# GpSimd start-up sequence: constant fills of the value tile and zero-padding of the two down-projection weight tiles

A Trainium2 kernel in raw Bass, reviewed for correctness before it was run.

## The reference

~~~python
import numpy as np
import jax
import jax.numpy as jnp
def _softmax(x, axis=-1):
    return jax.nn.softmax(x, axis=axis)
def _gelu(x):
    return jax.nn.gelu(x, approximate=True)
def _silu(x):
    return jax.nn.silu(x)
def _sigmoid(x):
    return jax.nn.sigmoid(x)
def _layernorm(x, axis=-1, eps=1e-05):
    m = jnp.mean(x, axis=axis, keepdims=True)
    v = jnp.var(x, axis=axis, keepdims=True)
    return (x - m) / jnp.sqrt(v + eps)
def _scatter_add(tgt, idx, src, axis=0):
    return tgt.at[idx].add(src)
def _segment_sum(src, seg, n):
    return jax.ops.segment_sum(src, seg, n)
kernel_name = 'mk_prb_d1_jaxref_r8_edf36e'
def setup_inputs(seed: int=0):
    np.random.seed(seed)
    _w = jnp.asarray
    def _L0_attn_setup():
        import jax, jax.numpy as jnp
        import numpy as np
        import math
        NUM_HEADS = 16
        def rotate_half(x):
            x1 = x[..., ::2]
            x2 = x[..., 1::2]
            return jnp.concatenate([-x2, x1], axis=-1)
        def rope_sin_cos(T, D):
            inv_freq = 1.0 / 10000.0 ** (jnp.arange(0, D, 2, dtype=jnp.float32) / D)
            pos = jnp.arange(T, dtype=jnp.float32)
            freqs = pos[:, None] * inv_freq[None, :]
            emb = jnp.concatenate([freqs, freqs], axis=-1)
            return (jnp.sin(emb)[None, None, :, :], jnp.cos(emb)[None, None, :, :])
        key = jax.random.key(seed)
        k1, k2, k3, k4, k5 = jax.random.split(key, 5)
        B, T, C = (2, 256, 128)
        s = 1.0 / math.sqrt(C)
        return {'x': jax.random.normal(k1, (B, T, C), dtype=jnp.float32), 'Wqkv': jax.random.normal(k2, (C, 3 * C), dtype=jnp.float32) * s, 'bqkv': jnp.zeros((3 * C,), dtype=jnp.float32), 'Wout': jax.random.normal(k3, (C, C), dtype=jnp.float32) * s, 'bout': jnp.zeros((C,), dtype=jnp.float32)}
    _L0_attn_in = _L0_attn_setup()
    def _L0_ffn_setup():
        import jax, jax.numpy as jnp
        import numpy as np
        B, S, D = (2, 256, 128)
        I = 64
        E = 16
        TOP_K = 2
        def _mlp(x, wg, wu, wd):
            return jnp.einsum('bsi,id->bsd', jax.nn.silu(x @ wg) * (x @ wu), wd)
        key = jax.random.key(seed)
        ks = jax.random.split(key, 10)
        sc_d = 1.0 / np.sqrt(D)
        sc_i = 1.0 / np.sqrt(I)
        return {'x': jax.random.normal(ks[0], (B, S, D), dtype=jnp.float32), 'gate_w': jax.random.normal(ks[1], (D, E), dtype=jnp.float32) * sc_d, 'gate_b': jnp.zeros((E,), dtype=jnp.float32), 'shared_wg': jax.random.normal(ks[2], (D, I), dtype=jnp.float32) * sc_d, 'shared_wu': jax.random.normal(ks[3], (D, I), dtype=jnp.float32) * sc_d, 'shared_wd': jax.random.normal(ks[4], (I, D), dtype=jnp.float32) * sc_i, 'experts_wg': jax.random.normal(ks[5], (E, D, I), dtype=jnp.float32) * sc_d, 'experts_wu': jax.random.normal(ks[6], (E, D, I), dtype=jnp.float32) * sc_d, 'experts_wd': jax.random.normal(ks[7], (E, I, D), dtype=jnp.float32) * sc_i}
    _L0_ffn_in = _L0_ffn_setup()
    _d = {'L0_attn_x': _L0_attn_in['x'], 'L0_attn_Wqkv': _L0_attn_in['Wqkv'], 'L0_attn_bqkv': _L0_attn_in['bqkv'], 'L0_attn_Wout': _L0_attn_in['Wout'], 'L0_attn_bout': _L0_attn_in['bout'], 'L0_ffn_gate_w': _L0_ffn_in['gate_w'], 'L0_ffn_gate_b': _L0_ffn_in['gate_b'], 'L0_ffn_shared_wg': _L0_ffn_in['shared_wg'], 'L0_ffn_shared_wu': _L0_ffn_in['shared_wu'], 'L0_ffn_shared_wd': _L0_ffn_in['shared_wd'], 'L0_ffn_experts_wg': _L0_ffn_in['experts_wg'], 'L0_ffn_experts_wu': _L0_ffn_in['experts_wu'], 'L0_ffn_experts_wd': _L0_ffn_in['experts_wd']}
    _x0 = _d['L0_attn_x']
    _d['L0_attn_x'] = jax.random.normal(jax.random.fold_in(jax.random.key(seed), 1), (8, 256, 128), dtype=_x0.dtype)
    del _x0
    return _d
def reference(L0_attn_x, L0_attn_Wqkv, L0_attn_bqkv, L0_attn_Wout, L0_attn_bout, L0_ffn_gate_w, L0_ffn_gate_b, L0_ffn_shared_wg, L0_ffn_shared_wu, L0_ffn_shared_wd, L0_ffn_experts_wg, L0_ffn_experts_wu, L0_ffn_experts_wd):
    def _L0_attn_ref(x, Wqkv, bqkv, Wout, bout):
        import jax, jax.numpy as jnp
        import numpy as np
        import math
        NUM_HEADS = 16
        def rotate_half(x):
            x1 = x[..., ::2]
            x2 = x[..., 1::2]
            return jnp.concatenate([-x2, x1], axis=-1)
        def rope_sin_cos(T, D):
            inv_freq = 1.0 / 10000.0 ** (jnp.arange(0, D, 2, dtype=jnp.float32) / D)
            pos = jnp.arange(T, dtype=jnp.float32)
            freqs = pos[:, None] * inv_freq[None, :]
            emb = jnp.concatenate([freqs, freqs], axis=-1)
            return (jnp.sin(emb)[None, None, :, :], jnp.cos(emb)[None, None, :, :])
        B, T, C = x.shape
        H = NUM_HEADS
        D = C // H
        qkv = x @ Wqkv + bqkv
        qkv = qkv.reshape(B, T, 3, H, D).transpose(2, 0, 3, 1, 4)
        q, k, v = (qkv[0], qkv[1], qkv[2])
        sin, cos = rope_sin_cos(T, D)
        q = q * cos + rotate_half(q) * sin
        k = k * cos + rotate_half(k) * sin
        scores = jnp.einsum('bhtd,bhsd->bhts', q, k) / math.sqrt(D)
        probs = jax.nn.softmax(scores, axis=-1)
        attn = jnp.einsum('bhts,bhsd->bhtd', probs, v)
        attn = attn.transpose(0, 2, 1, 3).reshape(B, T, C)
        return attn @ Wout + bout
    def _L0_ffn_ref(x, gate_w, gate_b, shared_wg, shared_wu, shared_wd, experts_wg, experts_wu, experts_wd):
        import jax, jax.numpy as jnp
        import numpy as np
        B, S, D = (2, 256, 128)
        I = 64
        E = 16
        TOP_K = 2
        def _mlp(x, wg, wu, wd):
            return jnp.einsum('bsi,id->bsd', jax.nn.silu(x @ wg) * (x @ wu), wd)
        router_logits = jax.nn.sigmoid(x @ gate_w + gate_b)
        expert_values, expert_indices = jax.lax.top_k(router_logits, k=TOP_K)
        expert_values = expert_values / jnp.sum(expert_values, axis=-1, keepdims=True)
        hg = jnp.einsum('bsd,edi->bsei', x, experts_wg)
        hu = jnp.einsum('bsd,edi->bsei', x, experts_wu)
        all_outputs = jnp.einsum('bsei,eid->bsed', jax.nn.silu(hg) * hu, experts_wd)
        selected = jnp.take_along_axis(all_outputs, expert_indices[..., None], axis=2)
        expert_weighted = jnp.sum(expert_values[..., None] * selected, axis=2)
        return x + _mlp(x, shared_wg, shared_wu, shared_wd) + expert_weighted
    x = L0_attn_x
    xn = _layernorm(x, axis=-1)
    x = x + _L0_attn_ref(xn, L0_attn_Wqkv, L0_attn_bqkv, L0_attn_Wout, L0_attn_bout) + _L0_ffn_ref(xn, L0_ffn_gate_w, L0_ffn_gate_b, L0_ffn_shared_wg, L0_ffn_shared_wu, L0_ffn_shared_wd, L0_ffn_experts_wg, L0_ffn_experts_wu, L0_ffn_experts_wd)
    return x
_drawn_inputs = setup_inputs
def setup_inputs(seed=0):
    import zlib
    import numpy as np
    out = dict(_drawn_inputs(seed))
    spreads = {'L0_attn_bqkv': (0.0, 0.1), 'L0_attn_bout': (0.0, 0.1), 'L0_ffn_gate_b': (0.0, 0.1)}
    factors = {}
    for name, (base, spread) in spreads.items():
        noise = np.random.default_rng([zlib.crc32(name.encode()), seed]).standard_normal(out[name].shape)
        drawn = base * np.exp(spread * noise) if base else spread * noise
        out[name] = jnp.asarray(drawn.astype(out[name].dtype))
    for name, factor in factors.items():
        out[name] = (out[name] * factor).astype(out[name].dtype)
    return out
~~~

## The kernel before

This version failed with a data race:

~~~text
RaceCondition: Serialization hazard (Pool instruction with Q7 core 4 writing SBUF partitions 64-79 then Pool instruction with Q7 core 0 writing SBUF partitions 64-79): the earlier instruction is Pool instruction #12 and engine Pool is only synchronized with Pool instructions through #10 when the current instruction issues; two Q7 cores both reading, or both writing, the same 16 SBUF partitions at the same time can corrupt data and hang the Pool engine (seen on trn2 hardware). Make the Pool engine wait for the earlier instruction's completion before it issues the current one.
Earlier instruction:
I-3792 :  PL Memset out=[dt.float32@vx_set+280:[[4096, 128], [512, 8], [32, 8], [1, 8]]] mode=Const constant=1065353216  update:S[vx_const]++1
Current instruction:
I-3793 :  PL Memset out=[dt.float32@wd_even_set+139264:[[2176, 64], [1, 2176]]] mode=Const constant=0 
~~~

Parts that the change does not touch are left out, as marked.

~~~python
import numpy as np
import concourse.bass as bass
from concourse import mybir
from contextlib import ExitStack
B, T, C, H, D = 8, 256, 128, 16, 8
E, I, TOPK = 16, 64, 2
P = 128
GB = 2
G = B // GB
GT = GB * T
NTB = GT // P
NT = G * NTB
SB = T // P
NQ = 4
QB = H // NQ
NBLK = B * QB
LEAD = 4
NX = E + 1
PRODUCTS = ((0, 0), (1, 0), (2, 0), (0, 1), (1, 1), (0, 2))
RUNS = (((0, 3, 0), (3, 2, 0), (5, 1, 0)), ((0, 3, 0), (3, 2, 1), (5, 1, 2)))
WRITES = sum(len(runs) for runs in RUNS)
TERMS = len(PRODUCTS)
PARTS = 3
KROWS = TERMS * D
MROW = 2 * KROWS
MROWS = 2 * PARTS
KALL = MROW + MROWS
SCALE = float(D) ** -0.5
EPS = 1e-5
QT = 4
QUADS = 12
TILES = QT * QUADS
SLOTS = TILES * P
ALLQ = G + QUADS
RING = 3
OUTS = 3
SPLIT_STAGES = 5
PART_STAGES = (1, 3, 4)
FIRST, LAST = -LEAD, NBLK + 1
FIRST_SHARED, FIRST_SPARSE = 0, 8
XRING = 4
SPLIT_BLOCK = {
# ... lines 43 to 46 left out
SCRATCH_BLOCK = {2: -1, 3: 2, 4: 9, 5: 10, 6: 17, 7: 19}
ROUTE_STAGES = 12
ROUTE_STEP = 4 * FIRST + 1
PLACE_STAGES = 7
PLACE_STEP = -2
SORTED_LEAD = 4
SCATTER_BLOCK = 1
SCATTERS = 5
RESIDUAL_BLOCK = {-4: 2, -3: 3}
GATHER_BLOCK = 21
GATHERS = 2
GATHER_TILES = tuple(range(NT - NTB, NT)) + tuple(range(NT - NTB))
# ... lines 59 to 93 left out
PROLOGUE = (("X", 0), ("Q0", 0), ("Q1", 0), ("K0", 0), ("K1", 0), ("X", 1), ("X", 2), ("X", 3), ("GATE", 0),
            ("V", 0))
EPILOGUE = (("T2", B - 1), ("O1", B - 1))
PLAN = plan()
# ... lines 98 to 125 left out
def layer_kernel(nc, x, wqk, wv, bias, wout, bout, gate_w, gate_b, wgu, wd,
                 cos, sin, ident, identb, iota, steps128, earlier, before, tileno, kones, out):
    f32, bf16, u32, i32 = mybir.dt.float32, mybir.dt.bfloat16, mybir.dt.uint32, mybir.dt.int32
    ALU = mybir.AluOpType
    ACT = mybir.ActivationFunctionType
    AX = mybir.AxisListType
    S_USE, F_USE = score_uses(), ring_uses()
    q_dram = nc.dram_tensor("q_parts", [B, 4, NQ, KROWS, T], bf16).ap()
    k_dram = nc.dram_tensor("k_parts", [B, 4, NQ, KROWS, T], bf16).ap()
    xs_dram = nc.dram_tensor("x_sorted", [SLOTS, C], f32).ap()
    ys_dram = nc.dram_tensor("y_sorted", [SLOTS, C], f32).ap()
    ctx = ExitStack()
    with ctx:
        def sb(name, shape, dt=f32):
            return ctx.enter_context(nc.sbuf_tensor(name, shape, dt))
        def ps(name):
            return ctx.enter_context(nc.psum_tensor(name, [P, 512], f32))
        def sem(name):
            return ctx.enter_context(nc.semaphore(name))
# ... lines 145 to 160 left out
        wgu_sb = sb("wgu_sb", [P, NX * P])
        wd_sb = [sb("wd_even", [P, NX * C]), sb("wd_odd", [P, NX * C])]
        x_sb = sb("x_sb", [P, G, NTB, C])
        stats = sb("stats", [P, G, NTB, 6])
# ... lines 165 to 209 left out
        PV, F = ps("PV"), [ps("Fa"), ps("Fb"), ps("Fc")]
        ld_x = [sem(f"ld_x{g}") for g in range(G)]
        ld_id, ld_idb, ld_wqk, ld_bias, ld_rope, ld_kones = (sem("ld_" + s) for s in ("id", "idb", "wqk", "bias", "rope", "kones"))
        ld_wv, ld_wout, ld_gate, ld_up, ld_down, ld_route = (sem("ld_" + s) for s in ("wv", "wout", "gate", "up", "down", "route"))
        consts_ready, ys_zeroed, hat_zeroed, vx_const, wd_zeroed = (sem(s) for s in (
            "consts_ready", "ys_zeroed", "hat_zeroed", "vx_const", "wd_zeroed"))
        xs_zeroed = sem("xs_zeroed")
        stats_ready, std_ready, shift_ready, xn_first, xn_later = (sem(s) for s in (
# ... lines 218 to 256 left out
        def _(sp):
# ... lines 258 to 276 left out
            sp.dma_start(wgu_sb[:], wgu).then_inc(ld_up, 16)
            sp.wait_ge(wd_zeroed, 1)
            for z in range(2):
                sp.dma_start(wd_sb[z][I * z:I * (z + 1), :], wd).then_inc(ld_down, 16)
            sp.dma_start(wout_sb[:], wout).then_inc(ld_wout, 16)
            sp.dma_start(bout_sb[:], bout.broadcast_to([P, C])).then_inc(ld_wout, 16)
# ... lines 283 to 356 left out
        def _(pe):
# ... lines 358 to 368 left out
            def fill(kind, n):
# ... lines 370 to 439 left out
                elif kind == "D":
                    if n == 0:
                        pe.wait_ge(ld_down, 32)
                        pe.wait_ge(wd_zeroed, 1)
                    emptied(pe, ("H", n))
                    at = [E * C] * QT if n < G else owners[n]
                    for t in range(QT):
                        pair = hidT[:, n % 2, (t // 2) * P:(t // 2 + 1) * P]
                        last = nc.tensor.matmul(bank[:, t * C:(t + 1) * C], pair, wd_sb[t % 2][:, bass.ds(at[t], C)],
                                                start=True, stop=True)
                elif kind == "T1":
# ... lines 451 to 531 left out
        def _(act):
# ... lines 533 to 535 left out
            def read(kind, n):
# ... lines 537 to 541 left out
                elif kind == "V":
                    filled(act, key)
                    if n == 0:
                        act.wait_ge(vx_const, 1)
                    elif n >= 2:
                        act.wait_ge(pv_done, QB * GB * (n - 1))
# ... lines 548 to 619 left out
        def _(dve):
# ... lines 621 to 624 left out
            def settled():
                dve.wait_ge(dve_step, counted[0])
            def after(instruction):
                step(instruction)
                settled()
# ... lines 630 to 635 left out
            def variances(gs):
                settled()
                for g in gs:
                    for t in range(NTB):
                        last = nc.vector.bn_aggr(mv[:, g, t, :], stats[:, g, t, :])
                after(last)
                nc.vector.tensor_scalar(veps[:, gs[0]:gs[-1] + 1], mv[:, gs[0]:gs[-1] + 1, :, 1], EPS, None,
                                        ALU.add).then_inc(stats_ready, 1)
            def inverse_std(gs, count):
                dve.wait_ge(std_ready, count)
                after(nc.vector.reciprocal(rstd[:, gs[0]:gs[-1] + 1], std[:, gs[0]:gs[-1] + 1]))
            def route(stage):
                if stage == 0:
# ... lines 649 to 658 left out
                elif stage < 10:
                    settled()
                    for t in range(NTB * (stage - 6), NTB * (stage - 5)):
                        last = nc.vector.max_index(topi[:, t, :], top[:, t, :], sig[:, t, :])
                    if stage == 6:
                        last = nc.vector.tensor_tensor(den2[:], top[:, :, 0:1], top[:, :, 1:2], ALU.add)
                    step(last)
                elif stage == 10:
                    settled()
                    nc.vector.tensor_copy(topf[:], topi[:, :, 0:TOPK])
                    after(nc.vector.reciprocal(den2[:], den2[:]))
                    dve.wait_ge(ld_route, 80)
                    step(nc.vector.tensor_tensor(
                        hot[:], iota_sb[:].unsqueeze(1).unsqueeze(1).broadcast_to([P, NT, TOPK, E]),
                        topf[:].unsqueeze(3).broadcast_to([P, NT, TOPK, E]), ALU.is_equal))
                elif stage == 11:
                    settled()
                    nc.vector.tensor_tensor(mask[:, 0:NT, :], hot[:, :, 0, :], hot[:, :, 1, :], ALU.add).then_inc(mask_ready, 1)
                    step(nc.vector.scalar_tensor_tensor(wk[:], top[:, :, 0:TOPK], 0.5,
                                                        den2[:].broadcast_to([P, NT, TOPK]), ALU.mult, ALU.mult))
            def place_rows(stage):
                key = ("RANK", 0)
                counts = bank_of(key)[:, 0:(NT + 1) * E].rearrange("p (t e) -> p t e", e=E)
                if stage == 0:
                    filled(dve, key)
                    after(nc.vector.tensor_copy(base[:], counts[:, NT, :]))
                    step(nc.vector.tensor_tensor(
                        over[:], steps_sb[:].unsqueeze(1).broadcast_to([P, E, E]),
                        base[:].unsqueeze(2).broadcast_to([P, E, E]), ALU.is_lt))
                elif stage == 1:
                    settled()
                    step(nc.vector.tensor_reduce(ntile[:], over[:], axis=AX.X, op=ALU.add))
                elif stage == 2:
                    settled()
                    step(nc.vector.tensor_tensor(over[:], before_sb[:], ntile[:].unsqueeze(1).broadcast_to([P, E, E]),
                                                 ALU.mult))
                elif stage == 3:
                    settled()
                    step(nc.vector.tensor_reduce(base[:], over[:], axis=AX.X, op=ALU.add))
                elif stage == 4:
                    settled()
                    nc.vector.tensor_tensor(place[:], counts[:, 0:NT, :], base[:].unsqueeze(1).broadcast_to([P, NT, E]),
                                            ALU.add).then_inc(f_read[F_USE[key] % RING], 1)
                    step(nc.vector.scalar_tensor_tensor(ends[:], ntile[:], float(P), base[:], ALU.mult, ALU.add))
                elif stage == 5:
                    emptied(dve, key)
                    after(nc.vector.tensor_tensor(
                        placed[:], hot[:], place[:].unsqueeze(2).broadcast_to([P, NT, TOPK, E]), ALU.mult))
                    after(nc.vector.tensor_reduce(topf[:], placed[:], axis=AX.X, op=ALU.add))
                    nc.vector.tensor_copy(slot_of[:], topf[:]).then_inc(slot_ready, 1)
                elif stage == 6:
                    settled()
                    after(nc.vector.tensor_tensor(
                        passed[:], ends[0:1].unsqueeze(1).broadcast_to([1, TILES, E]),
                        tileno_sb[:].unsqueeze(2).broadcast_to([1, TILES, E]), ALU.is_le))
                    after(nc.vector.tensor_reduce(owner[:], passed[:], axis=AX.X, op=ALU.add))
                    nc.vector.tensor_scalar(owner_at[:], owner[:], float(E - 1), float(P), ALU.min,
                                            ALU.mult).then_inc(owner_ready, 1)
            def maxima_to_rows(h):
                if h >= 2:
                    dve.wait_ge(max_ld[(h - 2) % 4], 16 * ((h - 2) // 4 + 1))
                use = S_USE["M", h]
                dve.wait_ge(s1_ready, use + 1)
                nc.vector.tensor_copy(mT[0:MROWS * NQ, h % 2, :],
                                      S1[use % 2].bitcast(bf16)[0:MROWS * NQ, 0:T]).then_inc(s1_read, 1)
            def combine(p):
                t, slot = GATHER_TILES[p], p % NTB
                dve.wait_ge(gathered[slot], 16 * TOPK * (p // NTB + 1))
                g, at = t // NTB, t % NTB
                emptied(dve, ("D", g))
                if g < G - 1:
                    emptied(dve, ("O1", GB * g + 1))
                for k in range(TOPK):
                    if k:
                        dve.wait_ge(picked_added, TOPK * p + k)
                    nc.vector.scalar_tensor_tensor(resid[:, g, at, :], picked[:, slot, k, :], wk[:, t, k:k + 1],
                                                   resid[:, g, at, :], ALU.mult, ALU.add).then_inc(picked_added, 1)
            def read(kind, n):
                key = (kind, n)
                bank, done = bank_of(key), f_read[F_USE[key] % RING]
                if kind in ("Q0", "Q1", "K0", "K1"):
                    w, half = "QK".index(kind[0]), int(kind[1])
                    if n == 0:
                        dve.wait_ge(ld_rope, 32)
                        dve.wait_ge(ld_bias, 16)
                    else:
                        dve.wait_ge(parts_done[1], PARTS * (2 * n - 1 + w))
                    filled(dve, key)
                    nc.vector.scalar_tensor_tensor(rope[:, w, half, :], bank[:], bias_sb[:, 2 * w + half:2 * w + half + 1],
                                                   (cos_sb, sin_sb)[half][:], ALU.add, ALU.mult).then_inc(done, 1)
                elif kind == "U":
                    both = bank[:].rearrange("p (t u i) -> p t u i", u=2, i=I)
                    dve.wait_ge(th_ready, n + 1)
                    nc.vector.scalar_tensor_tensor(th[:, n % 2], th[:, n % 2], 1.0, both[:, :, 0, :],
                                                   ALU.add, ALU.mult).then_inc(th_scaled, 1)
                    if n >= 2:
                        filled(dve, ("H", n - 2))
                    dve.wait_ge(th_scaled, n + 1)
                    nc.vector.tensor_tensor(hid[:, n % 2].rearrange("p (t i) -> p t i", i=I), th[:, n % 2],
                                            both[:, :, 1, :], ALU.mult).then_inc(done, 1)
                elif kind == "D" and n < G:
                    filled(dve, key)
                    dve.wait_ge(bout_added, n + 1)
                    flat = resid[:, n].rearrange("p t c -> p (t c)")
                    nc.vector.scalar_tensor_tensor(flat, bank[:], 0.5, flat, ALU.mult, ALU.add).then_inc(done, 1)
                elif kind == "T1":
                    filled(dve, key)
                    both = bank[:].rearrange("p (u a k) -> p u a k", u=2 * SB, k=2 * D)
                    after(nc.vector.reciprocal(rden[:], both[:, :, :, D]))
                    if n:
                        filled(dve, ("T2", n - 1))
                    nc.vector.tensor_tensor(attn[:].rearrange("p t (u a d) -> p (t u) a d", u=2, d=D),
                                            both[:, :, :, 0:D],
                                            rden[:].unsqueeze(3).broadcast_to([P, 2 * SB, 2 * NQ, D]),
                                            ALU.mult).then_inc(done, 1)
                elif kind == "O1":
                    first, end = projected_tiles(n)
                    g = n // GB
                    into = resid[:, g, first:end, :].rearrange("p t c -> p (t c)")
                    emptied(dve, ("D", g))
                    if g == G - 1:
                        dve.wait_ge(picked_added, TOPK * NTB)
                    filled(dve, key)
                    nc.vector.tensor_tensor(into, into, bank[:, first * P:end * P], ALU.add).then_inc(done, 1)
            nc.vector.memset(k_hat[0:MROW, 0].rearrange("p a r t -> p (a r t)").bitcast(u32), 0).then_inc(hat_zeroed, 1)
            moments([0])
            variances([0])
            moments([1])
            inverse_std([0], 1)
            for t in range(NTB):
                nc.vector.tensor_scalar(xn[:, 0, t, :], x_sb[:, 0, t, :], mv[:, 0, t, 0:1], rstd[:, 0, t:t + 1],
                                        ALU.subtract, ALU.mult).then_inc(xn_first, 1)
            moments([2])
            moments([3])
            variances([1, 2, 3])
            read("Q0", 0)
            read("Q1", 0)
            inverse_std([1, 2, 3], 2)
            nc.vector.scalar_tensor_tensor(shift[:, 1:], mv[:, 1:, :, 0], -1.0, rstd[:, 1:], ALU.mult,
                                           ALU.mult).then_inc(shift_ready, 1)
            read("K0", 0)
            read("K1", 0)
            for key in (("Q1", 0), ("K1", 0)):
                emptied(dve, key)
            for stage in range(SPLIT_STAGES):
                for w in range(2):
                    if stage - 1 in PART_STAGES:
                        dve.wait_ge(parts_done[0], 2 * PART_STAGES.index(stage - 1) + w + 1)
                    elif stage:
                        dve.wait_ge(dve_step, counted[0] - 1 + (w if stage == 1 else 0))
                    last = split_stage(nc.vector, dve, stage, w, 0, 0)
                    if stage in PART_STAGES:
                        last.then_inc(parts_done[0], 1)
                    else:
                        step(last)
            def at_step(blk, i):
                at = 4 * blk + i
                for kind, n in items_before(blk, i):
                    read(kind, n)
                for p in range(NT):
                    if combine_step(p) == at:
                        combine(p)
            for blk, i in steps():
                q = blk + LEAD
                at_step(blk, i)
                if 0 <= q < NBLK:
                    use = S_USE["max", q * NQ + i]
                    if i == 0 and q % 2 == 0 and q >= 8:
                        dve.wait_ge(md_ready, q // 2 - 3)
                    dve.wait_ge(s1_ready, use + 1)
                    nc.vector.tensor_reduce(mx[:, (q // QB) % 2, (q // 2) % 2, :, q % 2, i],
                                            S1[use % 2][:].rearrange("p (t s) -> p t s", t=SB),
                                            axis=AX.X, op=ALU.max, negate=True).then_inc(s1_read, 1)
                if i == 0 and transposed_half(blk) is not None:
                    maxima_to_rows(transposed_half(blk))
                stage = 4 * blk + i - ROUTE_STEP
                if 0 <= stage < ROUTE_STAGES:
                    route(stage)
                stage = 4 * blk + i - PLACE_STEP
                if 0 <= stage < PLACE_STAGES:
                    place_rows(stage)
            for kind, n in EPILOGUE:
                read(kind, n)
        @block.gpsimd
        def _(pool):
            counted = [0]
            def after(instruction):
                counted[0] += 1
                instruction.then_inc(pool_step, 1)
                pool.wait_ge(pool_step, counted[0])
            nc.gpsimd.memset(k_hat[0:MROW, 1].rearrange("p a r t -> p (a r t)").bitcast(u32), 0).then_inc(hat_zeroed, 1)
            nc.gpsimd.memset(ys[:, 0].rearrange("p t c -> p (t c)"), 0.0).then_inc(ys_zeroed, 1)
            nc.gpsimd.memset(one_row[:], 1.0)
            nc.gpsimd.memset(ones_sb[:], 1.0)
            nc.gpsimd.memset(mask[:, NT, :], 0.0).then_inc(consts_ready, 1)
            after(nc.gpsimd.memset(vx[:].rearrange("p g t r a k -> p (g t r a k)"), 0.0))
            for r in range(2):
                last = nc.gpsimd.memset(vx[:, :, :, r, :, 2 * D * r + D:2 * D * r + 2 * D].rearrange(
                    "p g t a k -> p (g t) a k"), 1.0)
            last.then_inc(vx_const, 1)
            nc.gpsimd.memset(wd_sb[0][I:P, :], 0.0)
            nc.gpsimd.memset(wd_sb[1][0:I, :], 0.0).then_inc(wd_zeroed, 1)
            def split_batch(w, g, slot):
                for kind in ("Q0", "Q1") if w == 0 else ("K0", "K1"):
                    emptied(pool, (kind, g))
                for stage in range(SPLIT_STAGES):
                    instruction = split_stage(nc.gpsimd, pool, stage, w, g, slot)
                    if stage not in PART_STAGES:
                        after(instruction)
                        continue
                    instruction.then_inc(parts_done[slot], 1)
                    if stage < SPLIT_STAGES - 1:
                        pool.wait_ge(parts_done[slot], PARTS * (2 * g + w) + PART_STAGES.index(stage) + 1)
            def residual(g):
                if g == 0:
                    pool.wait_ge(xn_first, NTB)
                    pool.wait_ge(ld_wout, 32)
                else:
                    pool.wait_ge(xn_later, NTB * g)
                after(nc.gpsimd.tensor_tensor(resid[:, g], x_sb[:, g], xn[:, g], ALU.add))
                nc.gpsimd.tensor_tensor(resid[:, g], resid[:, g], bout_sb[:].unsqueeze(1).broadcast_to([P, NTB, C]),
                                        ALU.add).then_inc(bout_added, 1)
            def split_maxima(h):
                slot, half = (h // 2) % 2, h % 2
                m = mx[:, slot, half].rearrange("p t r j -> p (t r) j")
                part = [md[:, :, :, k, :].rearrange("p t r j -> p (t r) j") for k in range(PARTS)]
                left = mrest[:].rearrange("p (a j) -> p a j", j=NQ)
                pool.wait_ge(s1_read, S_USE["max", 2 * NQ * (h + 1) - 1] + 1)
                if h:
                    pool.wait_ge(s1_ready, S_USE["M", h - 1] + 1)
                after(nc.gpsimd.tensor_scalar(part[0], m, 1.0, 1.0, ALU.mult, ALU.mult))
                after(nc.gpsimd.tensor_tensor(left, m, part[0], ALU.subtract))
                after(nc.gpsimd.tensor_scalar(part[1], left, 1.0, 1.0, ALU.mult, ALU.mult))
                nc.gpsimd.tensor_tensor(part[2], left, part[1], ALU.subtract).then_inc(md_ready, 1)
            def scatter(t, k):
                pool.wait_ge(xs_zeroed, 16)
                pool.wait_ge(slot_ready, 1)
                nc.gpsimd.indirect_dma_start(xs_dram, bass.IndirectOffsetOnAxis(ap=slot_of[:, t, k:k + 1], axis=0),
                                             xn[:, t // NTB, t % NTB, :], None).then_inc(scattered, 16)
            def gather(p, k):
                if p == 0 and k == 0:
                    for j in range(OUTS):
                        pool.wait_ge(ys_done[j], 16 * (QUADS // OUTS))
                if p >= NTB and k == 0:
                    pool.wait_ge(picked_added, TOPK * (p - NTB + 1))
                nc.gpsimd.indirect_dma_start(picked[:, p % NTB, k, :], None, ys_dram, bass.IndirectOffsetOnAxis(
                    ap=slot_of[:, GATHER_TILES[p], k:k + 1], axis=0)).then_inc(gathered[p % NTB], 16)
            for w in range(2):
                split_batch(w, 0, 1)
            residual(0)
            residual(1)
            for blk in range(FIRST, LAST + 1):
                if negated_half(blk) is not None:
                    split_maxima(negated_half(blk))
                for (g, w, slot), at in SPLIT_BLOCK.items():
                    if blk == at:
                        split_batch(w, g, slot)
                if blk in RESIDUAL_BLOCK:
                    residual(RESIDUAL_BLOCK[blk])
                first = SCATTERS * (blk - SCATTER_BLOCK)
                for n in range(max(first, 0), min(first + SCATTERS, TOPK * NT)):
                    scatter(n // TOPK, n % TOPK)
                first = GATHERS * (blk - GATHER_BLOCK)
                for p in range(max(first, 0), min(first + GATHERS, NT)):
                    for k in range(TOPK):
                        gather(p, k)
    return nc
def score_order():
    half, parity, j, d = np.unravel_index(np.arange(C), (2, 2, NQ, D))
    return (8 * half + 2 * j + parity) * D + d
def rope_tables():
    d = score_order() % D
    freq = (np.float32(1.0) / np.float32(10000.0) ** (np.arange(0, D, 2, dtype=np.float32) / np.float32(D))).astype(np.float32)
    angle = (np.arange(T, dtype=np.float32)[None, :] * freq[d % (D // 2)][:, None]).astype(np.float32)
    sign = np.where(d < D // 2, -1.0, 1.0).astype(np.float32)[:, None]
    return (np.tile(np.cos(angle).astype(np.float32), (1, GB)),
            np.tile((np.sin(angle) * sign).astype(np.float32), (1, GB)))
def kernel(**inputs):
    import concourse.bacc as bacc
    from concourse.bass_utils import run_bass_kernel_spmd
    a = {k: np.asarray(v) for k, v in inputs.items()}
    c = score_order()
    d = c % D
    source = c - d + np.where(d < D // 2, 2 * d + 1, 2 * (d - D // 2))
    w, bq = a["L0_attn_Wqkv"], a["L0_attn_bqkv"]
    q, k, v = (slice(i * C, (i + 1) * C) for i in range(3))
    cos, sin = rope_tables()
    kones = np.zeros((MROWS, H // 2, 2, T), np.float32)
    for r in range(2):
        kones[PARTS * r:PARTS * (r + 1), :, r] = 1.0
    bf = mybir.dt.np(mybir.dt.bfloat16)
    gate = np.concatenate([a["L0_ffn_experts_wg"], a["L0_ffn_shared_wg"][None]], axis=0)
    up = np.concatenate([a["L0_ffn_experts_wu"], a["L0_ffn_shared_wu"][None]], axis=0)
    down = np.concatenate([a["L0_ffn_experts_wd"], a["L0_ffn_shared_wd"][None]], axis=0)
    order = np.arange(P)
    arrays = {
        "x": a["L0_attn_x"].reshape(G, NTB, P, C).transpose(0, 2, 1, 3),
        "wqk": np.stack([w[:, q][:, c], w[:, q][:, source], w[:, k][:, c], w[:, k][:, source]], axis=1),
        "wv": w[:, v],
        "bias": np.stack([bq[q][c], bq[q][source], bq[k][c], bq[k][source], bq[v]], axis=1),
        "wout": a["L0_attn_Wout"], "bout": a["L0_attn_bout"].reshape(1, C),
        "gate_w": a["L0_ffn_gate_w"], "gate_b": a["L0_ffn_gate_b"].reshape(1, 1, E),
        "wgu": np.concatenate([gate, up], axis=2).transpose(1, 0, 2).reshape(C, NX * P),
        "wd": down.transpose(1, 0, 2).reshape(I, NX * C),
        "cos": cos, "sin": sin,
        "ident": np.eye(P, dtype=np.float32), "identb": np.eye(P).astype(bf),
        "iota": np.tile(np.arange(E, dtype=np.float32), (P, 1)),
        "steps128": np.tile(P * np.arange(E, dtype=np.float32), (P, 1)),
        "earlier": (order[:, None] < order[None, :]).astype(np.float32).astype(bf),
        "before": np.tile(P * (np.arange(E)[None, :] < np.arange(E)[:, None]).astype(np.float32), (P, 1, 1)),
        "tileno": P * np.arange(TILES, dtype=np.float32)[None, :],
        "kones": kones.astype(bf),
    }
    nc = bacc.Bacc("TRN2", target_bir_lowering=False, num_devices=1)
    feeds, args = {}, []
    for name, array in arrays.items():
        array = np.ascontiguousarray(array)
        feeds[f"in_{name}"] = array
        args.append(nc.dram_tensor(f"in_{name}", array.shape, mybir.dt.from_np(array.dtype), kind="ExternalInput").ap())
    args.append(nc.dram_tensor("out", [G, P, NTB, C], mybir.dt.float32, kind="ExternalOutput").ap())
    layer_kernel(nc, *args)
    got = run_bass_kernel_spmd(nc, [feeds], core_ids=[0]).results[0]["out"]
    return got.transpose(0, 2, 1, 3).reshape(B, T, C)
~~~

## The change

The down-projection keeps two copies of the expert weights. `wd_even` carries data in partitions 0-63 and `wd_odd` in 64-127, with the other half zeroed, so one 128-row `hidT` pair can be contracted against either copy. The change orders the GpSimd memsets that zero those halves. GpSimd now waits for the ones fill of `vx` before the first weight memset, and for each weight memset before it goes on, so that no two Q7 cores work on the same 16 partitions at once.

~~~diff
--- before.py
+++ after.py
@@ -855,10 +855,12 @@
             for r in range(2):
                 last = nc.gpsimd.memset(vx[:, :, :, r, :, 2 * D * r + D:2 * D * r + 2 * D].rearrange(
                     "p g t a k -> p (g t) a k"), 1.0)
             last.then_inc(vx_const, 1)
-            nc.gpsimd.memset(wd_sb[0][I:P, :], 0.0)
+            pool.wait_ge(vx_const, 1)
+            after(nc.gpsimd.memset(wd_sb[0][I:P, :], 0.0))
             nc.gpsimd.memset(wd_sb[1][0:I, :], 0.0).then_inc(wd_zeroed, 1)
+            pool.wait_ge(wd_zeroed, 1)
             def split_batch(w, g, slot):
                 for kind in ("Q0", "Q1") if w == 0 else ("K0", "K1"):
                     emptied(pool, (kind, g))
                 for stage in range(SPLIT_STAGES):
~~~

## The check

The check is the build for the chip, then a run in the instruction-level simulator with its race detector on. The run must end, and the outputs must be finite and agree with the reference within bounds. The ways it can end:

A. it passes
B. a data race: two accesses to the same memory (SBUF, PSUM or DRAM) that nothing orders, a PSUM bank conflict among them
C. a semaphore race: a wait that different increments can meet, or an increment or clear that is not ordered with a wait and can change what the wait sees
D. deadlock or hang: instructions wait on each other for ever, whether the build finds the cycle, the simulator stops, or the run times out
E. NaN or inf turns up in an output or on the way
F. wrong values: finite, but they differ from the reference by more than the check allows
G. a read of memory that was never written or still holds another tile's data, or an access out of bounds
H. the build refuses the kernel: no space, an operand or instruction that the hardware rules do not allow, or a check of the builder such as low-precision accumulation
I. the chip stops the program with an error

## The review, before the run

**Q7 core overlap, the reported fault.** The tool message puts core 0 on partitions 64-79 for `wd_sb[0][I:P, :]`, so cores are counted from the instruction's start partition. Before the change, Pool was synchronized through #10, the `vx` zero fill inside `after(...)`. #11 and #12 are the two ones fills, and #12 carries `then_inc(vx_const, 1)`. The new `pool.wait_ge(vx_const, 1)` can be met only by #12. It should also cover #11: both are 128-partition fills with the same core mapping, and the detector counts synchronization "through #N".

**Between the two weight memsets.** The first writes partitions 64-127 with cores 0-3, and the second writes 0-63 with cores 0-3. They share no partitions, and `after(...)` orders them anyway. The direction back to full-width work also matters: a later 128-partition instruction has cores 4-7 on 64-127, where cores 0-3 wrote. Both memsets are waited for (`pool_step`, then `wd_zeroed`) before `split_batch(0, 0, 1)`. This hazard is closed on both sides.

**Semaphore counts.** `after` raises `counted[0]` to 1 for the `vx` zero fill and to 2 for `wd_even`. Each wait follows its own increment, and later `after` calls use the same running count. A hidden absolute wait on `pool_step` would shift by one; none is visible. `vx_const` gets one increment and has two waiters, ACT at V 0 and now Pool. `wd_zeroed` gets one increment and is waited for by SP, PE and Pool at 1. Nothing visible clears either.

**Deadlock.** Pool waits only on instructions it has already issued. None of the memsets before them waits on another engine. SP's `sp.wait_ge(wd_zeroed, 1)` therefore always clears, and no cycle is added.

**Weight tiles.** The DMAs write `wd_sb[z][I * z:I * (z + 1), :]`, which is partitions 0-63 of even and 64-127 of odd. The memsets write the complements, so all 128 rows of both tiles are initialized. PE waits for `ld_down` at 32 (two DMAs of 16) and `wd_zeroed` at 1 on D 0, before its reads.

**Down-projection values.** A 128-column chunk of `hid` holds two 64-wide tiles, so transposed row is `(t % 2) * 64 + i`. `wd_sb[t % 2]` is nonzero on exactly those rows. The shared slice starts at 16*128 = 2048 and ends at 2176, the tile width. Routed owners are capped at 15. Each `t` writes its own 128 columns with `start=True`, and there is no accumulation across `t`. The 0.5 of the tanh form of silu appears in the D read and in `wk`.

**Other Pool work.** `residual`, `split_maxima` and the visible fills start at partition 0, so core and partition keep the same pairing. Inside `split_maxima`, each dependent step is waited for with `after`. The body of `split_stage` is not shown; its intermediate stages are waited for by `after` or `parts_done`, and only the last stage of a batch is left open.

**Scatter and gather.** `scatter` waits for `slot_ready` and `xs_zeroed`, and `xn` was waited for in the `residual` calls. `gather` reuses a `picked` slot only after `picked_added` reaches `TOPK * (p - NTB + 1)`. These counts hold.

**Least trust.** The previous run stopped at the fourteenth or so Pool instruction, so it vouches for nothing later. The likeliest remaining trouble is an indirect DMA issued behind the unwaited last operation of `split_maxima`. If its offset read of `slot_of` counts as Q7 access by other cores, the same hazard could return. Nothing shown says that it does. The skipped `split_stage` body is the other unknown.

**Build and numerics.** The change adds no tiles and no new instruction forms, and the earlier version built and simulated. Values are unchanged.

A 73%, B 14%, C 2%, D 3%, E 1%, F 4%, G 1%, H 1%, I 1%.

Forecast: A.

## The result

The version failed with a data race.

~~~text
RaceCondition: Single-core race (core 0)
READ(rest) without proper synchronization with prior op WRITE(rest) which is DVE instruction #52, but this READ is only synchronized with DVE instructions through #51.
Prior Instruction I-3106 : DVE TensorTensor wait:S[parts_done0]>=2 out=[dt.float32@rest_set+512:[[1024, 128], [1, 256]]] in=[dt.float32@rope_set+1024:[[2048, 128], [1, 256]], dt.bfloat16@parts_set+1536:[[3072, 128], [1, 256]]] op=AluOpType.subtract  update:S[dve_step]++1
Current Instruction I-3110 : DVE TensorScalarPtr wait:S[dve_step]>=11 out=[dt.bfloat16@parts_set+2048:[[3072, 128], [1, 256]]] in=[dt.float32@rest_set+512:[[1024, 128], [1, 256]], 1, 1] op0=AluOpType.mult reverse0=False op1=AluOpType.mult reverse1=False apply_transpose=False is_tensor_scalar_addr=False is_scalar_tensor_tensor=False is_tensor_tensor_scan=False negate_second_output=False  update:S[parts_done0]++1
~~~

## The repair

A later version passed the same check. Against the failing version:

~~~diff
--- before.py
+++ after.py
@@ -794,29 +794,31 @@
             read("Q0", 0)
             read("Q1", 0)
             inverse_std([1, 2, 3], 2)
             nc.vector.scalar_tensor_tensor(shift[:, 1:], mv[:, 1:, :, 0], -1.0, rstd[:, 1:], ALU.mult,
                                            ALU.mult).then_inc(shift_ready, 1)
             read("K0", 0)
             read("K1", 0)
             for key in (("Q1", 0), ("K1", 0)):
                 emptied(dve, key)
+            summed = [0, 0]
             for stage in range(SPLIT_STAGES):
                 for w in range(2):
                     if stage - 1 in PART_STAGES:
                         dve.wait_ge(parts_done[0], 2 * PART_STAGES.index(stage - 1) + w + 1)
                     elif stage:
-                        dve.wait_ge(dve_step, counted[0] - 1 + (w if stage == 1 else 0))
+                        dve.wait_ge(dve_step, summed[w])
                     last = split_stage(nc.vector, dve, stage, w, 0, 0)
                     if stage in PART_STAGES:
                         last.then_inc(parts_done[0], 1)
                     else:
                         step(last)
+                        summed[w] = counted[0]
             def at_step(blk, i):
                 at = 4 * blk + i
                 for kind, n in items_before(blk, i):
                     read(kind, n)
                 for p in range(NT):
                     if combine_step(p) == at:
                         combine(p)
             for blk, i in steps():
                 q = blk + LEAD
~~~

## Which parts matter

Each of these was run through the same check:

- only the part of the repair at lines 803 to 803 (from `for stage in range(SPLIT_STAGES):`) of the failing version: failed with a data race, as before
- the repair without its part at lines 808 to 808 (from `dve.wait_ge(dve_step, counted[0] - 1 + (w if stage == 1 else 0))`) of the failing version: failed with a data race, as before
- the repair without its part at lines 814 to 814 (from `def at_step(blk, i):`) of the failing version: failed with a data race ("RaceCondition: Single-core race (core 0) / READ(rope) without proper synchronization with prior op WRITE(rope) which is DVE instruction #47, but this READ is only synchronized with DVE instructions through #46. / Prior Instruction I-3097 : DVE TensorTensor wait:S[f_read1]>=2 out=[dt.float32@rope_set:[[2048, 128], [1, 256]]] in=[dt.float32@rope_set:[[2048, 128], [1, 256]], dt.float32@rope_set+512:[[2048, 128], [1, 256]]] op=AluOpType.add  update:S[dve_step]++1")

## Why

**The fault.** It is in the Vector engine's own split loop, where `w` is 0 for Q and 1 for K:

`dve.wait_ge(dve_step, counted[0] - 1 + (w if stage == 1 else 0))`

`PART_STAGES` is (1, 3, 4). Stages 0 and 2 therefore end in `step(last)`, and stages 1, 3 and 4 raise `parts_done[0]`. The wait under `elif stage:` is reached only at stages 1 and 3. Stages 2 and 4 wait on `parts_done[0]` instead.

**The count.** Let N be the value of `counted[0]` before the loop.

- Stage 0 brings the count to N+1 (`w` 0) and N+2 (`w` 1).
- Stage 1 waits for N+2-1+0 = N+1 and N+2-1+1 = N+2. Both are right.
- Stage 2 brings the count to N+3 (`w` 0) and N+4 (`w` 1).
- Stage 3 waits for N+4-1+0 = N+3 for both values of `w`. K needs N+4.

**How the message comes about.** It shows `wait:S[dve_step]>=11`, so N is 8 and K's stage 2 raises the semaphore to 12.

The prior instruction waits for `S[parts_done0]>=2`, which is `2 * 0 + 1 + 1`: stage 2 with `w` 1. Its input `rope_set+1024` fits, because a row of `rope` is 2048 elements and one `w` is half of that. It writes `rest_set+512`. The current instruction reads those bytes and writes `parts_set+2048`, which is stage 3 with `w` 1.

The numbers agree too. The last part run reports the stage 0 write of `rope_set` with `w` 0 as DVE #47. One instruction per stage and `w` then makes stage 2 #51 and #52. Waiting for 11 synchronizes through #51, exactly as the tool says.

**The repair.** `summed[w] = counted[0]` records the count that each `w` reached at its own last `step`. `dve.wait_ge(dve_step, summed[w])` waits for it. The stage 1 waits stay at 9 and 10, and stage 3 for `w` 0 stays at 11. Stage 3 for `w` 1 rises from 11 to 12. This is a cure: K's reader now waits for K's writer.

**The runs of parts.**

- `summed = [0, 0]` alone fails as before, since nothing reads it.
- Keeping the old wait line fails as before.
- Leaving out the record after `step(last)` makes every such wait a wait for 0. The first reader of `rope` then races with #47, synchronized only through #46.

So the new wait and the record are both needed, and the initial list only serves them. Replacing the old expression by `counted[0] - 1 + w` gives the same four numbers and would be a smaller repair (not run).

**What has nothing to do with it.** The Pool lines changed in this version are on another engine and touch none of `rope`, `rest` or `parts`. The faulty wait was already in the version before, whose run was reported at a Pool hazard. The repaired kernel keeps the new Pool waits and passes, so they suffice for that hazard in this check.

**Not settled.** No run shows whether every one of the new Pool waits is needed, nor whether the stale read would have changed a value in the simulator.

## On a chip

Probably little harm, though nothing in the code guarantees it. The Trainium skill's "VectorE: DVE Perf Modes" page says program order does not make a same-engine read-after-write safe and reports stale reads between consecutive Vector instructions, but it also reports that one intervening Vector instruction removed them in the cases measured, and here stage 3 for `w` 0 lies between writer and reader. If the read were stale, K's second bf16 part would be computed from an old `rest`; no chip run is shown.

## The review in hindsight

The review missed the fault and put its main weight on A. It stated the decisive warning itself: "The previous run stopped at the fourteenth or so Pool instruction, so it vouches for nothing later." It then followed that warning only into Pool code and gave the least trust to the indirect DMAs.

What went wrong is an omission. The sentence "its intermediate stages are waited for by `after` or `parts_done`" was written about Pool and holds for Pool's `split_batch`, which handles one `w` at a time and waits after every summing stage. The Vector engine runs the same `split_stage` in its own loop, interleaves two values of `w`, and waits by a computed number. That loop was never counted.

Its lines were enough to raise the fault. At stage 3, `counted[0] - 1 + (w if stage == 1 else 0)` gives the same number for both values of `w`, although stage 2 has just stepped twice. Pool's `after` between stages 2 and 3 suggests that stage 3 needs its own stage 2. The instruction's operands were first visible in the tool's message.

The analysis of the Pool hazard itself held: no run after the change reports it.

## What to carry to other kernels

When a fix clears the first race a tool reports, count the waits in the code the stopped run did not vouch for, on every engine, not only near the fix. Where a loop interleaves two streams and waits on one running counter, write the number each stream waits for next to the number its own producer reaches, stage by stage. A special case for one stage, such as `w if stage == 1 else 0`, must be checked at every other stage that reaches the same line; recording the count per stream, as the repair does, removes the arithmetic.
